# A change to a kernel

A Trainium2 kernel in raw Bass for eight cores. Each change is traced through the code before it is run; then its result is given, and at the end why.

## The inputs

From the reference program:

~~~python
kernel_name = 'mk_xattn_ffn_d1_seqx_r8_41d876'
~~~

The reference program's inputs, by name, type and shape, before any split over the cores:

~~~text
x: float32 [4, 256, 256]
ctx_1024: float32 [4, 256, 128]
L0_xattn_in_proj_w: float32 [256, 128]
L0_xattn_conv_w: float32 [256, 4]
L0_xattn_conv_b: float32 [256]
L0_xattn_x_proj_w: float32 [40, 256]
L0_xattn_dt_proj_w: float32 [256, 8]
L0_xattn_dt_proj_b: float32 [256]
L0_xattn_A_log: float32 [256, 16]
L0_xattn_D: float32 [256]
L0_ffn_wg: float32 [8, 256]
L0_ffn_gate_w: float32 [8, 256, 512]
L0_ffn_up_w: float32 [8, 256, 512]
L0_ffn_down_w: float32 [8, 512, 256]
L0_ffn_shared_gate_w: float32 [256, 512]
L0_ffn_shared_up_w: float32 [256, 512]
L0_ffn_shared_down_w: float32 [512, 256]
~~~

## The kernel

This version passes the check below. Parts that the changes do not touch are left out, as marked.

~~~python
from contextlib import ExitStack
import concourse.bass as bass
from concourse import mybir
F32 = mybir.dt.float32
F32R = mybir.dt.float32r
BF16 = mybir.dt.bfloat16
ALU = mybir.AluOpType
ACT = mybir.ActivationFunctionType
AX_X = mybir.AxisListType.X
P = 128
CORES = 8
B = 4
L = 256
OWN = 128
WIN = 2 * OWN
DM = 128
H = 256
KH = H // P
NS = 16
DR = 8
DC = 4
I = 512
IC = I // P
E = 8
EPS = 1e-5
BC = 2 * NS
R_HIGH, R_DT, R_MID, R_LOW = range(0, P, 2 * NS)
SHARED = E
NG = 4
GROUPS = NS // NG
UNITS = [(k, g) for k in range(KH) for g in range(GROUPS)]
BLOCKS = WIN // P
KINDS = 3
GATE, UP, DOWN = range(KINDS)
TAP_ORDER = [(0, 1), (0, 2), (1, 1), (0, 3), (1, 2), (1, 3)]
MAT = KH * I
EXPERTS = [SHARED] + list(range(E))
STEPS = len(EXPERTS)
RAW = 8
SPLIT = 11
BEFORE = 9
ROUND_AHEAD = 1
SPLIT_AHEAD = 1
assert IC * H == MAT and WIN == L and BLOCKS == 2
def use_order():
    order = []
    for i in range(STEPS + 2):
        if i < STEPS:
            order += [(i, GATE), (i, UP)]
        if i >= 2:
            order.append((i - 2, DOWN))
    return order
ORDER = use_order()
MATS = len(ORDER)
PLACE = {m: n for n, m in enumerate(ORDER)}
ON_VECTOR = {15, 19, 23}
C_CTX = 0
C_INW = C_CTX + DC - 1 + WIN
C_TAPS = C_INW + H
C_CONVB = C_TAPS + KH * DC
C_FIRST = C_CONVB + KH
C_XPW = C_FIRST
C_IDENT = C_XPW + KH * (P + NS)
C_SEL = C_IDENT + P
C_LIVE = C_SEL + NS
C_ALOG = C_LIVE + 1
C_D = C_ALOG + KH * NS
C_RANK = C_D + KH
C_WG = C_RANK + E
C_END = C_WG + KH * E
def build(nc, xz, xo, params, dt_w, weights, out):
    with ExitStack() as stack:
        def sb(name, shape, dt=F32):
            return stack.enter_context(nc.sbuf_tensor(name, shape, dt))
        def sem(name):
            return stack.enter_context(nc.semaphore(name))
        par = sb("par", [P, C_END])
        dtw = sb("dtw", [DR + 1, H])
        xz_sb = sb("xz_sb", [P, KH, H])
        xo_sb = sb("xo_sb", [P, H])
        w_raw = [sb(f"w_raw{i}", [P, MAT]) for i in range(RAW)]
        w_hi = [sb(f"w_hi{i}", [P, MAT], F32R) for i in range(SPLIT)]
        w_lo = [sb(f"w_lo{i}", [P, MAT], F32R) for i in range(SPLIT)]
        ctx = par[:, C_CTX:C_INW]
        in_w = par[:, C_INW:C_TAPS]
        taps = par[:, C_TAPS:C_CONVB].rearrange("p (k j) -> p k j", k=KH)
        conv_b = par[:, C_CONVB:C_FIRST]
        xp_w = par[:, C_XPW:C_IDENT].rearrange("p (k c) -> p k c", k=KH)
        ident = par[:, C_IDENT:C_SEL]
        live = par[:, C_LIVE:C_ALOG]
        a_log = par[:, C_ALOG:C_D]
        d_skip = par[:, C_D:C_RANK]
        rank = par[:, C_RANK:C_WG]
        wg = par[:, C_WG:C_END].rearrange("p (k e) -> p k e", k=KH)
        filler = sb("filler", [P, I], BF16)
        eps = sb("eps", [P, 1])
        sel = sb("sel", [P, NS], BF16)
        live_half = sb("live_half", [P, 1])
# ... lines 99 to 134 left out
        half_scale = sb("half_scale", [P, 1])
        x1 = sb("x1", [P, H])
        xc = sb("xc", [P, H])
        xc_t = sb("xc_t", [P, KH, P])
        xc_hi = sb("xc_hi", [P, KH, P], F32R)
        xc_lo = sb("xc_lo", [P, KH, P], F32R)
        small = sb("small", [P, 7])
        pick = sb("pick", [P, E])
        pick2 = sb("pick2", [P, E])
        both = sb("both", [P, E])
        wts = sb("wts", [P, E + 1])
        def flat(buf, i):
            return buf[:, :, :].rearrange("p n t -> p (n t)")[:, i * I:(i + 1) * I]
        tanh_g = [flat(decay[0], i) for i in range(2)]
        gated = [flat(decay[1], i) for i in range(2)]
        hid = [flat(state[0], i) for i in range(2)]
        hid_hi = [sb(f"hid_hi{i}", [P, IC, P], F32R) for i in range(2)]
        hid_lo = [sb(f"hid_lo{i}", [P, IC, P], F32R) for i in range(2)]
        result = sb("result", [P, H])
        ps_drive = [stack.enter_context(nc.psum_tensor(f"drives{i}", [P, 2 * I], F32)) for i in range(2)]
        bank = [ps_drive[i // 2][:, i % 2 * I:(i % 2 + 1) * I] for i in range(4)]
        bank += [stack.enter_context(nc.psum_tensor(f"bank{i}", [P, I], F32))[:, :] for i in range(4, 8)]
        ps_conv = bank[0:2]
        ps_xdbl = bank[0]
        ps_ut = bank[1].rearrange("p (k b c) -> p k b c", k=KH, b=BLOCKS)
        ps_tanh_z = bank[2][:, 0:H].rearrange("p (k t) -> p k t", k=KH)
        ps_filler = bank[3]
        ps_step = [bank[4 + k][:, 0:BLOCKS * P].rearrange("p (b c) -> p b c", b=BLOCKS) for k in range(KH)]
        ps_c = bank[4]
        ps_gt = bank[5][:, H:]
        ps_y = [bank[5], bank[6]]
        ps_bt = bank[7][:, 0:BLOCKS * NS]
        ps_delta = bank[6:8]
        ps_filler_late = bank[1]
        ps_xct = bank[2:4]
        ps_logits = bank[3][:, 0:E]
        ps_shifted = bank[3][:, 32:32 + E]
        ps_prob = bank[3][:, 64:64 + E]
        ps_rest = bank[3][:, 96:96 + E]
        ps_one1 = bank[3][:, 128:128 + E]
        ps_gate = bank[0:2]
        ps_up = bank[4:6]
        ps_hid = bank[6:8]
        ps_out = bank[2][:, 0:H]
        par_in, par2_in, dtw_in = sem("par_in"), sem("par2_in"), sem("dtw_in")
        xz_in, xo_in = sem("xz_in"), sem("xo_in")
        w_in = [sem(f"w_in{i}") for i in range(RAW)]
        out_stored = sem("out_stored")
        filler_set, eps_set, ones_set, zeros_set = sem("filler_set"), sem("eps_set"), sem("ones_set"), sem("zeros_set")
        sel_done, live_done = sem("sel_done"), sem("live_done")
        a_exp_done, a_neg_done = sem("a_exp_done"), sem("a_neg_done")
        d_half_done, diag_d_done = sem("d_half_done"), sem("diag_d_done")
        xin_done, tap0_done = sem("xin_done"), sem("tap0_done")
        taps_done = [sem(f"taps_done{k}") for k in range(KH)]
        tanh_u_done, u_done = sem("tanh_u_done"), sem("u_done")
        xdbl_done, bt_done, ut_done = sem("xdbl_done"), sem("bt_done"), sem("ut_done")
        dt_rows_done, rows_hi_done, row_rest_done, rows_done = sem("dt_rows_done"), sem("rows_hi_done"), sem("row_rest_done"), sem("rows_done")
        b_t_done, diag_b_done = sem("b_t_done"), sem("diag_b_done")
        dtp_done, abs_done, exp_done, step_w_done, ln_done = sem("dtp_done"), sem("abs_done"), sem("exp_done"), sem("step_w_done"), sem("ln_done")
        q_done, t_done, delta_done, du_done, turned_done = sem("q_done"), sem("t_done"), sem("delta_done"), sem("du_done"), sem("turned_done")
        decay_done, drive_done, scan_done, c_done = sem("decay_done"), sem("drive_done"), sem("scan_done"), sem("c_done")
        part_done, y_done = sem("part_done"), sem("y_done")
        zstats_link, zmv_done, zn_link, z_done = sem("zstats_link"), sem("zmv_done"), sem("zn_link"), sem("z_done")
        vneg_done, shift_done, tanh_z_done, gate2_done = sem("vneg_done"), sem("shift_done"), sem("tanh_z_done"), sem("gate2_done")
        root_done, lnv_done, rstd_done = sem("root_done"), sem("lnv_done"), sem("rstd_done")
        gt_done, gate_t_done = sem("gt_done"), sem("gate_t_done")
        xo_sum_done, gated_y_done, sum0_done, mean_done = sem("xo_sum_done"), sem("gated_y_done"), sem("sum0_done"), sem("mean_done")
        xc_done, xc_stats_done, mv_done, var_done = sem("xc_done"), sem("xc_stats_done"), sem("mv_done"), sem("var_done")
        xct_done, xc_hi_done, xc_lo_done, xc_t_done, x1_done = sem("xct_done"), sem("xc_hi_done"), sem("xc_lo_done"), sem("xc_t_done"), sem("x1_done")
        post_link, half_scale_done = sem("post_link"), sem("half_scale_done")
        logits_done, shifted_done, prob_done = sem("logits_done"), sem("shifted_done"), sem("prob_done")
        route_link = sem("route_link")
        one1_done, sum_done, share_done = sem("one1_done"), sem("sum_done"), sem("share_done")
        w_hi_done, lo_pool, lo_vector, mat_used = sem("w_hi_done"), sem("lo_pool"), sem("lo_vector"), sem("mat_used")
        tanh_done, gated_done, hid_done = sem("tanh_done"), sem("gated_done"), sem("hid_done")
        hidt_done, hid_hi_done, hid_lo_done = sem("hidt_done"), sem("hid_hi_done"), sem("hid_lo_done")
        result_done = sem("result_done")
        def lo_ready(n):
            if n in ON_VECTOR:
                return lo_vector, sum(m in ON_VECTOR for m in range(n + 1))
            return lo_pool, sum(m not in ON_VECTOR for m in range(n + 1))
        block = stack.enter_context(nc.Block())
        @block.sync
        def _(sp):
            sp.dma_start(par[:, 0:C_FIRST], params[:, 0:C_FIRST]).then_inc(par_in, 16)
            sp.dma_start(par[:, C_FIRST:], params[:, C_FIRST:]).then_inc(par2_in, 16)
            sp.dma_start(dtw[:, :], dt_w).then_inc(dtw_in, 16)
            sp.dma_start(xo_sb[:, :], xo).then_inc(xo_in, 16)
            for n, (i, m) in enumerate(ORDER):
                if n >= RAW:
                    sp.wait_ge(*lo_ready(n - RAW))
                sp.dma_start(w_raw[n % RAW][:, :], weights[EXPERTS[i], m]).then_inc(w_in[n % RAW], 16)
            sp.wait_ge(result_done, 1)
            sp.dma_start(out, result[:, :]).then_inc(out_stored, 16)
            sp.wait_ge(out_stored, 16)
        @block.tensor
        def _(pe):
            def keep_warm(count, bank_of=ps_filler, cols=I):
                for _ in range(count):
                    nc.tensor.matmul(bank_of[:, 0:cols], filler[:, 0:P], filler[:, 0:cols], start=True, stop=True)
            pe.wait_ge(filler_set, 1)
            keep_warm(9)
            pe.wait_ge(par_in, 16)
            for k in range(KH):
                nc.tensor.matmul(ps_conv[k][:, 0:DC - 1 + WIN], in_w[:, k * P:(k + 1) * P], ctx,
                                 start=True, stop=True).then_inc(xin_done, 1)
            for k, j in TAP_ORDER:
                pe.wait_ge(taps_done[k], j)
                keep_warm(2, cols=3 * P)
            def turn_u(k):
                for b in range(BLOCKS):
                    mm = nc.tensor.transpose(ps_ut[:, k, b, :], u2[:, k, b * P:(b + 1) * P], ident)
                mm.then_inc(ut_done, 1)
            pe.wait_ge(par2_in, 16)
            for k in range(KH):
                pe.wait_ge(u_done, k + 1)
                mm = nc.tensor.matmul(ps_xdbl[:, 0:WIN], xp_w[:, k, 0:P], u2[:, k, :], start=(k == 0), stop=(k == KH - 1))
                if k == 0:
                    turn_u(0)
            mm.then_inc(xdbl_done, 1)
            for b in range(BLOCKS):
                for k in range(KH):
                    mm = nc.tensor.matmul(ps_bt[:, b * NS:(b + 1) * NS], u2[:, k, b * P:(b + 1) * P], xp_w[:, k, P:P + NS],
                                          start=(b == 0 and k == 0), stop=(k == KH - 1), skip_group_check=True)
            mm.then_inc(bt_done, 1)
            pe.wait_ge(dt_rows_done, 1)
            pe.wait_ge(dtw_in, 16)
            for k in range(KH):
                for b in range(BLOCKS):
                    mm = nc.tensor.matmul(ps_step[k][:, b, :], dt_rows[:, b * P:(b + 1) * P], dtw[:, k * P:(k + 1) * P],
                                          start=(b == 0), stop=True, skip_group_check=True)
                mm.then_inc(dtp_done, 1)
            turn_u(1)
            def turn_delta(k):
                pe.wait_ge(delta_done, k + 1)
                for b in range(BLOCKS):
                    mm = nc.tensor.transpose(ps_delta[k][:, b * P:(b + 1) * P], delta_t[:, k, b, :], ident)
                mm.then_inc(turned_done, 1)
            def drives(u):
                k, g = UNITS[u]
# ... lines 275 to 279 left out
                for half in range(2):
                    to = ps_drive[1 - u % 2][:, half * I:(half + 1) * I].rearrange("p (n b t) -> p n b t", n=some, b=BLOCKS)
                    first = g * NG + half * some
                    for b in range(BLOCKS):
                        mm = nc.tensor.matmul(to[:, :, b, :], du_t[:, k, b, :], diag_b[:, b, first:first + some, :],
                                              start=(b == 0), stop=True, skip_group_check=True)
                mm.then_inc(drive_done, 1)
            def spread_c(u):
                k, g = UNITS[u]
                if u >= 1:
                    pe.wait_ge(part_done, u)
                for n in range(NG):
                    c = g * NG + n
                    mm = nc.tensor.matmul(ps_c[:, n * OWN:(n + 1) * OWN], sel[:, c:c + 1].to_broadcast([P, P]),
                                          rows[:, :], start=(n == 0), stop=True, skip_group_check=True)
                mm.then_inc(c_done, 1)
            def skip(k):
                nc.tensor.matmul(ps_y[k][:, 0:P], u2[:, k, OWN:], diag_d[:, k, :], start=True, stop=False,
                                 skip_group_check=True)
            def add_states(u):
                k, g = UNITS[u]
                pe.wait_ge(part_done, u + 1)
                for n in range(NG):
                    mm = nc.tensor.matmul(ps_y[k][:, 0:P], part[u % 2][:, n, :], ident, start=False,
                                          stop=(g == GROUPS - 1 and n == NG - 1), is_transpose=True, skip_group_check=True)
                mm.then_inc(y_done, 1)
            turn_delta(0)
            pe.wait_ge(rows_done, 1)
# ... lines 308 to 313 left out
            for k in range(KH):
                mm = nc.tensor.transpose(ps_gt[:, k * P:(k + 1) * P], gate2[:, k, :], ident)
            mm.then_inc(gt_done, 1)
            pe.wait_ge(du_done, KH)
            drives(1)
            pe.wait_ge(diag_d_done, 1)
            pe.wait_ge(gate_t_done, 1)
            skip(0)
            for u in range(len(UNITS)):
                if u + 2 < len(UNITS):
                    drives(u + 2)
                if u == GROUPS:
                    pe.wait_ge(decay_done, GROUPS)
                    skip(1)
                add_states(u)
                if u + 1 < len(UNITS):
                    spread_c(u + 1)
            pe.wait_ge(gated_y_done, KH)
            keep_warm(3, ps_filler_late)
            for k in range(KH):
                pe.wait_ge(xc_done, k + 1)
                nc.tensor.transpose(ps_xct[k][:, 0:P], xc[:, k * P:(k + 1) * P], ident).then_inc(xct_done, 1)
            def logits():
                pe.wait_ge(xc_t_done, KH)
                for k in range(KH):
                    mm = nc.tensor.matmul(ps_logits, xc_t[:, k, :], wg[:, k, :], start=(k == 0), stop=(k == KH - 1))
                mm.then_inc(logits_done, 1)
            def project(i, m):
                n = PLACE[i, m]
                s = n % SPLIT
                pe.wait_ge(w_hi_done, n + 1)
                out_bank = (ps_gate if m == GATE else ps_up)[i % 2]
                if i >= 2:
                    pe.wait_ge(*((gated_done, i - 1) if m == GATE else (hid_done, i - 1)))
                elif i == 1 and m == UP:
                    pe.wait_ge(x1_done, 1)
                low_terms = [(xc_lo, w_hi), (xc_hi, w_lo)]
                todo = [(x, w, k) for x, w in [(xc_hi, w_hi)] + (low_terms if n else low_terms[::-1]) for k in range(KH)]
                for t, (x, w, k) in enumerate(todo):
                    if n == 0 and w is w_hi:
                        pe.wait_ge(xc_lo_done if x is xc_lo else xc_hi_done, k + 1)
                    if w is w_lo and k == 0:
                        pe.wait_ge(*lo_ready(n))
                    mm = nc.tensor.matmul(out_bank, x[:, k, :], w[s][:, k * I:(k + 1) * I],
                                          start=(t == 0), stop=(t == len(todo) - 1))
                mm.then_inc(mat_used, 1)
            def turn(i):
                pe.wait_ge(hid_done, i + 1)
                if i >= 2:
                    pe.wait_ge(hid_lo_done, i - 1)
                else:
                    pe.wait_ge(xc_t_done, KH)
                for c in range(IC):
                    mm = nc.tensor.transpose(ps_hid[i % 2][:, c * P:(c + 1) * P], hid[i % 2][:, c * P:(c + 1) * P], ident)
                mm.then_inc(hidt_done, 1)
            def down(i):
                n = PLACE[i, DOWN]
                s = n % SPLIT
                pe.wait_ge(w_hi_done, n + 1)
                pe.wait_ge(hid_hi_done, i + 1)
                low_terms = [(hid_hi, w_lo), (hid_lo, w_hi)]
                todo = [(hid_hi, w_hi)] + (low_terms if i else low_terms[::-1])
                for a, (h, w) in enumerate(todo):
                    if w is w_lo:
                        pe.wait_ge(*lo_ready(n))
                    if h is hid_lo:
                        pe.wait_ge(hid_lo_done, i + 1)
                    for c in range(IC):
                        mm = nc.tensor.matmul(ps_out, h[i % 2][:, c, :], w[s][:, c * H:(c + 1) * H],
                                              start=(i == 0 and a == 0 and c == 0),
                                              stop=(i == STEPS - 1 and a == len(todo) - 1 and c == IC - 1),
                                              skip_group_check=True)
                mm.then_inc(mat_used, 1)
            for i in range(STEPS + 2):
                if i < STEPS:
                    project(i, GATE)
                    if i == 0:
                        logits()
                    project(i, UP)
                if 1 <= i <= STEPS:
                    turn(i - 1)
                if i >= 2:
                    down(i - 2)
        @block.scalar
        def _(act):
            act.dma_start(xz_sb[:, :, :], xz.rearrange("(k p) h -> p k h", p=P)).then_inc(xz_in, 16)
            def split_hi(n):
                act.wait_ge(w_in[n % RAW], 16 * (n // RAW + 1))
                if n >= SPLIT:
                    act.wait_ge(mat_used, n - SPLIT + 1)
                nc.scalar.copy(w_hi[n % SPLIT][:, :], w_raw[n % RAW][:, :]).then_inc(w_hi_done, 1)
            def variance_log(at):
                nc.scalar.activation(lnv[:, at], mv[:, at, 1], ACT.Ln, bias=eps[:, :]).then_inc(lnv_done, 1)
            def inverse_root(at, count):
                act.wait_ge(lnv_done, count)
                nc.scalar.activation(rstd[:, at], lnv[:, at], ACT.Exp, scale=-0.5).then_inc(rstd_done, 1)
            def tables(name):
                act.preload_act_table_set(name)
            tables("natural_log_exp_and_others")
            act.wait_ge(par_in, 16)
            for k in range(KH):
                act.wait_ge(xin_done, k + 1)
                nc.scalar.activation(conv[:, k, :], ps_conv[k][:, 0:WIN], ACT.Identity, bias=conv_b[:, k:k + 1],
                                     scale=taps[:, k, 0:1]).then_inc(tap0_done, 1)
            act.wait_ge(eps_set, 1)
            act.wait_ge(zmv_done, 1)
# ... lines 420 to 439 left out
            def step_size(k):
                act.wait_ge(dtp_done, k + 1)
                nc.scalar.activation(step_abs[:, k, :, :], ps_step[k], ACT.Abs).then_inc(abs_done, 1)
            def step_exp(k):
                act.wait_ge(abs_done, k + 1)
                nc.scalar.activation(step_e[:, k, :, :], step_abs[:, k, :, :], ACT.Exp, scale=-1.0).then_inc(exp_done, 1)
            def step_1e(k):
                act.wait_ge(exp_done, k + 1)
                nc.scalar.activation(step_w[:, k, :, :], step_e[:, k, :, :], ACT.Identity, bias=1.0).then_inc(step_w_done, 1)
            def step_log(k):
                act.wait_ge(exp_done, k + 1)
                nc.scalar.activation(step_ln[:, k, :, :], step_e[:, k, :, :], ACT.Ln, bias=1.0).then_inc(ln_done, 1)
# ... lines 452 to 467 left out
            act.wait_ge(zeros_set, 1)
            act.wait_ge(a_neg_done, 1)
            split = 0
            for u, (k, g) in enumerate(UNITS):
                act.wait_ge(turned_done, k + 1)
                decays(u)
                if u == 0:
                    act.wait_ge(gt_done, 1)
                    nc.scalar.mul(gate_t[:, :], ps_gt, 0.5).then_inc(gate_t_done, 1)
                else:
                    split_hi(split)
                    split += 1
            while split < BEFORE:
                split_hi(split)
                split += 1
            for k in range(KH):
                act.wait_ge(xct_done, k + 1)
                nc.scalar.copy(xc_hi[:, k, :], ps_xct[k][:, 0:P]).then_inc(xc_hi_done, 1)
            act.wait_ge(mv_done, 1)
            variance_log(slice(KH, KH + 1))
            inverse_root(slice(KH, KH + 1), 2)
            tables("exp_and_others")
            act.wait_ge(half_scale_done, 1)
            for i in range(STEPS + 1):
                if i < STEPS:
                    act.wait_ge(mat_used, PLACE[i, GATE] + 1)
                    if i >= 2:
                        act.wait_ge(gated_done, i - 1)
                    nc.scalar.activation(tanh_g[i % 2], ps_gate[i % 2], ACT.Tanh,
                                         scale=half_scale[:, :]).then_inc(tanh_done, 1)
                if i == 0:
                    act.wait_ge(shifted_done, 1)
                    nc.scalar.activation(ps_prob, ps_shifted, ACT.Exp).then_inc(prob_done, 1)
                for late in range(KINDS):
                    if late == 1 and i >= 1:
                        act.wait_ge(hidt_done, i)
                        if i >= 3:
                            act.wait_ge(mat_used, PLACE[i - 3, DOWN] + 1)
                        nc.scalar.copy(hid_hi[(i - 1) % 2][:, :, :],
                                       ps_hid[(i - 1) % 2].rearrange("p (c t) -> p c t", c=IC)).then_inc(hid_hi_done, 1)
                    if split < min(MATS, BEFORE + ROUND_AHEAD + KINDS * i):
                        split_hi(split)
                        split += 1
        @block.gpsimd
        def _(pool):
            nc.gpsimd.memset(filler[:, :], 1.0).then_inc(filler_set, 1)
            nc.gpsimd.memset(eps[:, :], EPS).then_inc(eps_set, 1)
            nc.gpsimd.memset(dt_rows[:, :], 1.0).then_inc(ones_set, 1)
            nc.gpsimd.memset(decay[0][:, :, 0:1], 0.0)
            nc.gpsimd.memset(decay[1][:, :, 0:1], 0.0).then_inc(zeros_set, 1)
            pool.wait_ge(par2_in, 16)
            nc.gpsimd.tensor_copy(sel[:, :], par[:, C_SEL:C_LIVE]).then_inc(sel_done, 1)
            nc.gpsimd.tensor_scalar(live_half[:, :], live, 0.5, None, ALU.mult).then_inc(live_done, 1)
            pool.wait_ge(a_exp_done, 1)
            nc.gpsimd.tensor_scalar(a_neg[:, :], a_neg[:, :], -1.0, None, ALU.mult).then_inc(a_neg_done, 1)
            y, v, c, r = rstd[:, 0:KH], neg_half_v[:, 0:KH], nr[:, 0:KH], root[:, 0:KH]
            pool.wait_ge(vneg_done, 1)
            pool.wait_ge(rstd_done, 1)
            nc.gpsimd.tensor_tensor(c, y, v, ALU.mult).then_inc(zn_link, 1)
            pool.wait_ge(zn_link, 1)
            nc.gpsimd.tensor_tensor(c, c, y, ALU.mult).then_inc(zn_link, 1)
            pool.wait_ge(zn_link, 2)
            nc.gpsimd.tensor_scalar(c, c, 1.5, None, ALU.add).then_inc(zn_link, 1)
            pool.wait_ge(zn_link, 3)
            nc.gpsimd.tensor_tensor(r, c, y, ALU.mult).then_inc(root_done, 1)
            pool.wait_ge(root_done, 1)
            nc.gpsimd.tensor_scalar(half_root[:, :], r, 0.5, None, ALU.mult).then_inc(zn_link, 1)
            pool.wait_ge(zn_link, 4)
            nc.gpsimd.tensor_tensor(shift[:, :], neg_mean[:, :], half_root[:, :], ALU.mult).then_inc(shift_done, 1)
            def b_diagonals(g):
                for b in range(BLOCKS):
                    ins = nc.gpsimd.tensor_tensor(diag_b[:, b, g * NG:(g + 1) * NG, :],
                                                  ident.unsqueeze(1).to_broadcast([P, NG, P]),
                                                  b_t[:, b, g * NG:(g + 1) * NG].unsqueeze(2).to_broadcast([P, NG, P]), ALU.mult)
                ins.then_inc(diag_b_done, 1)
            def split_lo(n):
                pool.wait_ge(w_hi_done, n + 1)
                nc.gpsimd.tensor_tensor(w_lo[n % SPLIT][:, :], w_raw[n % RAW][:, :], w_hi[n % SPLIT][:, :].bitcast(F32),
                                        ALU.subtract).then_inc(lo_pool, 1)
            nc.gpsimd.tensor_scalar(d_half[:, :], d_skip, 0.5, None, ALU.mult).then_inc(d_half_done, 1)
            pool.wait_ge(b_t_done, 1)
            b_diagonals(0)
            b_diagonals(1)
            pool.wait_ge(d_half_done, 1)
            nc.gpsimd.tensor_tensor(diag_d[:, :, :], ident.unsqueeze(1).to_broadcast([P, KH, P]),
                                    d_half[:, :].unsqueeze(2).to_broadcast([P, KH, P]), ALU.mult).then_inc(diag_d_done, 1)
            b_diagonals(2)
            b_diagonals(3)
            for n in range(MATS):
                if n not in ON_VECTOR:
                    split_lo(n)
        @block.vector
        def _(dve):
            links = {}
            def link(ins, chain):
                links[chain.name] = links.get(chain.name, 0) + 1
                ins.then_inc(chain, 1)
                dve.wait_ge(chain, links[chain.name])
            def split_lo(n):
                dve.wait_ge(w_hi_done, n + 1)
                nc.vector.tensor_tensor(w_lo[n % SPLIT][:, :], w_raw[n % RAW][:, :], w_hi[n % SPLIT][:, :].bitcast(F32),
                                        ALU.subtract).then_inc(lo_vector, 1)
            dve.wait_ge(xz_in, 16)
            for k in range(KH):
                ins = nc.vector.bn_stats(stats[:, k, :], xz_sb[:, k, :])
            link(ins, zstats_link)
            for k in range(KH):
                ins = nc.vector.bn_aggr(mv[:, k, :], stats[:, k, :])
            ins.then_inc(zmv_done, 1)
            def norm_terms():
                dve.wait_ge(zmv_done, 1)
                nc.vector.tensor_scalar(neg_mean[:, :], mv[:, 0:KH, 0], -1.0, None, ALU.mult)
                nc.vector.tensor_scalar(neg_half_v[:, 0:KH], mv[:, 0:KH, 1], EPS, -0.5, ALU.add, ALU.mult).then_inc(vneg_done, 1)
            for k, j in TAP_ORDER:
                if j == 1:
                    dve.wait_ge(tap0_done, k + 1)
                else:
                    dve.wait_ge(taps_done[k], j - 1)
                nc.vector.scalar_tensor_tensor(out=conv[:, k, :], in0=ps_conv[k][:, j:j + WIN],
# ... lines 587 to 613 left out
            def step_sum(k):
                dve.wait_ge(exp_done, k + 1)
                nc.vector.scalar_tensor_tensor(out=ps_step[k], in0=ps_step[k], scalar=0.0,
                                               in1=step_e[:, k, :, :], op0=ALU.max, op1=ALU.add).then_inc(q_done, 1)
            def step_rest(k):
                dve.wait_ge(step_w_done, k + 1)
                dve.wait_ge(q_done, k + 1)
                nc.vector.scalar_tensor_tensor(out=ps_step[k], in0=step_w[:, k, :, :], scalar=-1.0,
                                               in1=ps_step[k], op0=ALU.add, op1=ALU.subtract).then_inc(t_done, 1)
            def step_total(k):
                dve.wait_ge(ln_done, k + 1)
                dve.wait_ge(t_done, k + 1)
                nc.vector.tensor_tensor(delta_t[:, k, :, :], step_ln[:, k, :, :], ps_step[k],
                                        ALU.subtract).then_inc(delta_done, 1)
            def step_u(k):
                dve.wait_ge(ut_done, KH)
                dve.wait_ge(delta_done, k + 1)
                nc.vector.scalar_tensor_tensor(out=du_t[:, k, :, :], in0=ps_ut[:, k, :, :], scalar=0.5,
                                               in1=delta_t[:, k, :, :], op0=ALU.mult, op1=ALU.mult).then_inc(du_done, 1)
            def scan(u):
                dve.wait_ge(drive_done, u + 1)
                dve.wait_ge(decay_done, u + 1)
                nc.vector.tensor_tensor_scan(state[u % 2][:, :, :].rearrange("p n t -> p (n t)"),
                                             decay[u % 2][:, :, :].rearrange("p n t -> p (n t)"), ps_drive[1 - u % 2][:, :], 0.0,
                                             ALU.mult, ALU.add).then_inc(scan_done, 1)
            def parts(u):
                dve.wait_ge(c_done, u + 1)
                dve.wait_ge(scan_done, u + 1)
                if u >= 2:
                    dve.wait_ge(y_done, u - 1)
                nc.vector.tensor_tensor(part[u % 2][:, :, :], state[u % 2][:, :, OWN:],
                                        ps_c.rearrange("p (n t) -> p n t", n=NG), ALU.mult).then_inc(part_done, 1)
            def gated_y(k):
                at = slice(k * P, (k + 1) * P)
                dve.wait_ge(y_done, (k + 1) * GROUPS)
                nc.vector.scalar_tensor_tensor(out=ps_y[k][:, 0:P], in0=ps_y[k][:, 0:P], scalar=1.0, in1=gate_t[:, at],
                                               op0=ALU.mult, op1=ALU.mult, accum_out=y_sum[:, k:k + 1]).then_inc(gated_y_done, 1)
# ... lines 651 to 660 left out
            dve.wait_ge(zeros_set, 1)
            for u in range(len(UNITS)):
                scan(u)
                if u == GROUPS + 1:
# ... lines 665 to 670 left out
                    nc.vector.tensor_scalar(sum0[:, :], y_sum[:, 0:1], xo_sum[:, :], None, ALU.add).then_inc(sum0_done, 1)
            gated_y(1)
            dve.wait_ge(gated_y_done, KH)
            dve.wait_ge(sum0_done, 1)
            nc.vector.tensor_scalar(mean[:, :], y_sum[:, 1:2], sum0[:, :], 1.0 / H, ALU.add, ALU.mult).then_inc(mean_done, 1)
            dve.wait_ge(mean_done, 1)
            for k in range(KH):
                at = slice(k * P, (k + 1) * P)
                nc.vector.scalar_tensor_tensor(out=xc[:, at], in0=ps_y[k][:, 0:P], scalar=mean[:, :], in1=xo_sb[:, at],
                                               op0=ALU.subtract, op1=ALU.add).then_inc(xc_done, 1)
            for k in range(KH):
                dve.wait_ge(xc_done, k + 1)
                nc.vector.bn_stats(stats[:, KH + k, :], xc[:, k * P:(k + 1) * P]).then_inc(xc_stats_done, 1)
            dve.wait_ge(xc_stats_done, KH)
            nc.vector.bn_aggr(mv[:, KH, :], stats[:, KH:, :]).then_inc(mv_done, 1)
            for k in range(KH):
                dve.wait_ge(xc_hi_done, k + 1)
                nc.vector.tensor_tensor(xc_lo[:, k, :], ps_xct[k][:, 0:P], xc_hi[:, k, :].bitcast(F32),
                                        ALU.subtract).then_inc(xc_lo_done, 1)
            dve.wait_ge(mv_done, 1)
            nc.vector.tensor_scalar(neg_half_v[:, KH:KH + 1], mv[:, KH, 1:2], EPS, -0.5, ALU.add, ALU.mult).then_inc(var_done, 1)
            for k in range(KH):
                nc.vector.tensor_copy(xc_t[:, k, :], ps_xct[k][:, 0:P]).then_inc(xc_t_done, 1)
            for k in range(KH):
                at = slice(k * P, (k + 1) * P)
                ins = nc.vector.tensor_tensor(x1[:, at], ps_y[k][:, 0:P], xo_sb[:, at], ALU.add)
            ins.then_inc(x1_done, 1)
            y, v, c = rstd[:, KH:], neg_half_v[:, KH:], nr[:, KH:]
            dve.wait_ge(var_done, 1)
            dve.wait_ge(rstd_done, 2)
            link(nc.vector.tensor_scalar(c, y, v, y, ALU.mult, ALU.mult), post_link)
            nc.vector.tensor_scalar(root[:, KH:], c, 1.5, y, ALU.add, ALU.mult).then_inc(root_done, 1)
            dve.wait_ge(root_done, 2)
            nc.vector.tensor_scalar(half_scale[:, :], root[:, KH:], 0.5, None, ALU.mult).then_inc(half_scale_done, 1)
            link(nc.vector.tensor_scalar(wts[:, E:E + 1], root[:, KH:], 0.5, root[:, KH:], ALU.mult, ALU.mult), post_link)
            split = [n for n in range(MATS) if n in ON_VECTOR]
            def route(ins):
                link(ins, route_link)
            def routes():
                dve.wait_ge(logits_done, 1)
                route(nc.vector.tensor_reduce(small[:, 0:1], ps_logits, AX_X, ALU.max))
                nc.vector.tensor_scalar(ps_shifted, ps_logits, small[:, 0:1], root[:, KH:], ALU.subtract,
                                        ALU.mult).then_inc(shifted_done, 1)
                yield
                dve.wait_ge(prob_done, 1)
                route(nc.vector.scalar_tensor_tensor(out=pick[:, :], in0=ps_shifted, scalar=0.0, in1=rank,
                                                     op0=ALU.is_equal, op1=ALU.mult))
                route(nc.vector.tensor_reduce(small[:, 1:2], pick[:, :], AX_X, ALU.max))
                yield
                route(nc.vector.scalar_tensor_tensor(out=ps_rest, in0=rank, scalar=small[:, 1:2], in1=ps_prob,
                                                     op0=ALU.not_equal, op1=ALU.mult))
                route(nc.vector.tensor_reduce(small[:, 2:3], ps_rest, AX_X, ALU.max))
                nc.vector.tensor_scalar(ps_one1, rank, small[:, 1:2], None, ALU.is_equal).then_inc(one1_done, 1)
                nc.vector.tensor_scalar(small[:, 4:5], small[:, 2:3], 1.0, None, ALU.add).then_inc(sum_done, 1)
                route(nc.vector.scalar_tensor_tensor(out=pick2[:, :], in0=ps_rest, scalar=small[:, 2:3], in1=rank,
                                                     op0=ALU.is_equal, op1=ALU.mult))
                dve.wait_ge(sum_done, 1)
                nc.vector.reciprocal(small[:, 5:6], small[:, 4:5]).then_inc(share_done, 1)
                route(nc.vector.tensor_reduce(small[:, 3:4], pick2[:, :], AX_X, ALU.max))
                dve.wait_ge(share_done, 1)
                nc.vector.tensor_scalar(small[:, 6:7], small[:, 5:6], wts[:, E:E + 1], None, ALU.mult).then_inc(share_done, 1)
                dve.wait_ge(one1_done, 1)
                route(nc.vector.scalar_tensor_tensor(out=both[:, :], in0=rank, scalar=small[:, 3:4], in1=ps_one1,
                                                     op0=ALU.is_equal, op1=ALU.max))
                dve.wait_ge(share_done, 2)
                route(nc.vector.scalar_tensor_tensor(out=wts[:, 0:E], in0=both[:, :], scalar=small[:, 6:7], in1=ps_prob,
                                                     op0=ALU.mult, op1=ALU.mult))
            routing = routes()
            next(routing)
            for i in range(STEPS + 1):
                if i < STEPS:
                    dve.wait_ge(tanh_done, i + 1)
                    nc.vector.scalar_tensor_tensor(out=gated[i % 2], in0=tanh_g[i % 2], scalar=1.0, in1=ps_gate[i % 2],
                                                   op0=ALU.add, op1=ALU.mult).then_inc(gated_done, 1)
                    next(routing, None)
                    dve.wait_ge(gated_done, i + 1)
                    dve.wait_ge(mat_used, PLACE[i, UP] + 1)
                    if i >= 2:
                        dve.wait_ge(hidt_done, i - 1)
                    e = EXPERTS[i]
                    nc.vector.scalar_tensor_tensor(out=hid[i % 2], in0=gated[i % 2], scalar=wts[:, e:e + 1],
                                                   in1=ps_up[i % 2], op0=ALU.mult, op1=ALU.mult).then_inc(hid_done, 1)
                if i >= 1:
                    dve.wait_ge(hid_hi_done, i)
                    if i >= 3:
                        dve.wait_ge(mat_used, PLACE[i - 3, DOWN] + 1)
                    nc.vector.tensor_tensor(hid_lo[(i - 1) % 2][:, :, :],
                                            ps_hid[(i - 1) % 2].rearrange("p (c t) -> p c t", c=IC),
                                            hid_hi[(i - 1) % 2][:, :, :].bitcast(F32), ALU.subtract).then_inc(hid_lo_done, 1)
                if i < STEPS:
                    while split and split[0] < BEFORE + SPLIT_AHEAD + KINDS * i:
                        split_lo(split.pop(0))
            dve.wait_ge(x1_done, 1)
            dve.wait_ge(mat_used, MATS)
            nc.vector.tensor_tensor(result[:, :], ps_out, x1[:, :], ALU.add).then_inc(result_done, 1)
def kernel(x, ctx_1024, L0_xattn_in_proj_w, L0_xattn_conv_w, L0_xattn_conv_b, L0_xattn_x_proj_w,
           L0_xattn_dt_proj_w, L0_xattn_dt_proj_b, L0_xattn_A_log, L0_xattn_D, L0_ffn_wg, L0_ffn_gate_w,
           L0_ffn_up_w, L0_ffn_down_w, L0_ffn_shared_gate_w, L0_ffn_shared_up_w, L0_ffn_shared_down_w):
    import numpy as np
    import concourse.bacc as bacc
    from concourse.bass_utils import run_bass_kernel_spmd
    def halves(a):
        a = np.asarray(a).reshape(-1, P, int(np.prod(np.shape(a)[1:], dtype=int)))
        return a.transpose(1, 0, 2).reshape(P, -1)
    xp = np.zeros((H, P + NS), np.float32)
    sel = np.zeros((P, NS), np.float32)
# ... lines 777 to 783 left out
    down = np.concatenate([np.asarray(L0_ffn_down_w), np.asarray(L0_ffn_shared_down_w)[None]])
    weights = np.ascontiguousarray(
        np.stack([np.stack([halves(gate[e]), halves(up[e]), halves(down[e])]) for e in range(E + 1)]))
    dt_w = np.ascontiguousarray(np.concatenate([np.asarray(L0_xattn_dt_proj_w).T, np.asarray(L0_xattn_dt_proj_b)[None]]))
    x, ctx_1024 = np.asarray(x), np.asarray(ctx_1024)
    in_maps = []
    for core in range(CORES):
# ... lines 791 to 796 left out
        params = np.concatenate([
# ... lines 798 to 800 left out
            np.tile(np.arange(E, 0, -1, dtype=np.float32), (P, 1)), halves(np.asarray(L0_ffn_wg).T)], axis=1)
        in_maps.append({
# ... lines 803 to 805 left out
            "dt_w": dt_w,
            "weights": weights,
        })
    nc = bacc.Bacc("TRN2", target_bir_lowering=False, num_devices=CORES)
    args = [nc.dram_tensor(name, a.shape, mybir.dt.from_np(a.dtype), kind="ExternalInput").ap()
            for name, a in in_maps[0].items()]
    args.append(nc.dram_tensor("out", (OWN, H), F32, kind="ExternalOutput").ap())
    build(nc, *args)
    result = run_bass_kernel_spmd(nc, in_maps, core_ids=list(range(CORES)))
    return np.concatenate([result.results[core]["out"] for core in range(CORES)]).reshape(B, L, H)
~~~

## The check

Each version is built for the chip and then run in the instruction-level simulator with its race detector on. The run must end, and the outputs must be finite and agree with the reference within bounds. A version can fail by a data race, a semaphore race, a deadlock, NaN or inf, wrong values, a read of memory that it has not written, or a refusal by the build. The simulator fills memory that was never written with NaN and refuses most reads of bytes that still belong to an earlier tile.

## Change 1, to the kernel above

~~~diff
--- before.py
+++ after.py
@@ -37,8 +37,8 @@
 EXPERTS = [SHARED] + list(range(E))
 STEPS = len(EXPERTS)
 RAW = 8
-SPLIT = 11
-BEFORE = 9
+SPLIT = 9
+BEFORE = 8
 ROUND_AHEAD = 1
 SPLIT_AHEAD = 1
 assert IC * H == MAT and WIN == L and BLOCKS == 2
@@ -53,7 +53,10 @@
 ORDER = use_order()
 MATS = len(ORDER)
 PLACE = {m: n for n, m in enumerate(ORDER)}
-ON_VECTOR = {15, 19, 23}
+WHOLE = [n for n, (i, _) in enumerate(ORDER) if i == 0]
+SPLITS = [n for n in range(MATS) if n not in WHOLE]
+TURN = {n: j for j, n in enumerate(SPLITS)}
+ON_VECTOR = {12, 16, 20}
 C_CTX = 0
 C_INW = C_CTX + DC - 1 + WIN
 C_TAPS = C_INW + H
@@ -79,6 +82,7 @@
         xz_sb = sb("xz_sb", [P, KH, H])
         xo_sb = sb("xo_sb", [P, H])
         w_raw = [sb(f"w_raw{i}", [P, MAT]) for i in range(RAW)]
+        w_whole = [sb(f"w_whole{m}", [P, MAT]) for m in range(KINDS)]
         w_hi = [sb(f"w_hi{i}", [P, MAT], F32R) for i in range(SPLIT)]
         w_lo = [sb(f"w_lo{i}", [P, MAT], F32R) for i in range(SPLIT)]
         ctx = par[:, C_CTX:C_INW]
@@ -148,6 +152,7 @@
         tanh_g = [flat(decay[0], i) for i in range(2)]
         gated = [flat(decay[1], i) for i in range(2)]
         hid = [flat(state[0], i) for i in range(2)]
+        hid_t = sb("hid_t", [P, IC, P])
         hid_hi = [sb(f"hid_hi{i}", [P, IC, P], F32R) for i in range(2)]
         hid_lo = [sb(f"hid_lo{i}", [P, IC, P], F32R) for i in range(2)]
         result = sb("result", [P, H])
@@ -179,6 +184,7 @@
         par_in, par2_in, dtw_in = sem("par_in"), sem("par2_in"), sem("dtw_in")
         xz_in, xo_in = sem("xz_in"), sem("xo_in")
         w_in = [sem(f"w_in{i}") for i in range(RAW)]
+        whole_in = [sem(f"whole_in{m}") for m in range(KINDS)]
         out_stored = sem("out_stored")
         filler_set, eps_set, ones_set, zeros_set = sem("filler_set"), sem("eps_set"), sem("ones_set"), sem("zeros_set")
         sel_done, live_done = sem("sel_done"), sem("live_done")
@@ -207,12 +213,12 @@
         one1_done, sum_done, share_done = sem("one1_done"), sem("sum_done"), sem("share_done")
         w_hi_done, lo_pool, lo_vector, mat_used = sem("w_hi_done"), sem("lo_pool"), sem("lo_vector"), sem("mat_used")
         tanh_done, gated_done, hid_done = sem("tanh_done"), sem("gated_done"), sem("hid_done")
-        hidt_done, hid_hi_done, hid_lo_done = sem("hidt_done"), sem("hid_hi_done"), sem("hid_lo_done")
+        hidt_done, hid_t_done, hid_hi_done, hid_lo_done = sem("hidt_done"), sem("hid_t_done"), sem("hid_hi_done"), sem("hid_lo_done")
         result_done = sem("result_done")
-        def lo_ready(n):
-            if n in ON_VECTOR:
-                return lo_vector, sum(m in ON_VECTOR for m in range(n + 1))
-            return lo_pool, sum(m not in ON_VECTOR for m in range(n + 1))
+        def lo_ready(j):
+            if j in ON_VECTOR:
+                return lo_vector, sum(m in ON_VECTOR for m in range(j + 1))
+            return lo_pool, sum(m not in ON_VECTOR for m in range(j + 1))
         block = stack.enter_context(nc.Block())
         @block.sync
         def _(sp):
@@ -221,9 +227,13 @@
             sp.dma_start(dtw[:, :], dt_w).then_inc(dtw_in, 16)
             sp.dma_start(xo_sb[:, :], xo).then_inc(xo_in, 16)
             for n, (i, m) in enumerate(ORDER):
-                if n >= RAW:
-                    sp.wait_ge(*lo_ready(n - RAW))
-                sp.dma_start(w_raw[n % RAW][:, :], weights[EXPERTS[i], m]).then_inc(w_in[n % RAW], 16)
+                if i == 0:
+                    sp.dma_start(w_whole[m][:, :], weights[EXPERTS[i], m]).then_inc(whole_in[m], 16)
+                    continue
+                j = TURN[n]
+                if j >= RAW:
+                    sp.wait_ge(*lo_ready(j - RAW))
+                sp.dma_start(w_raw[j % RAW][:, :], weights[EXPERTS[i], m]).then_inc(w_in[j % RAW], 16)
             sp.wait_ge(result_done, 1)
             sp.dma_start(out, result[:, :]).then_inc(out_stored, 16)
             sp.wait_ge(out_stored, 16)
@@ -338,61 +348,77 @@
                 for k in range(KH):
                     mm = nc.tensor.matmul(ps_logits, xc_t[:, k, :], wg[:, k, :], start=(k == 0), stop=(k == KH - 1))
                 mm.then_inc(logits_done, 1)
+            def project_whole(m):
+                pe.wait_ge(whole_in[m], 16)
+                for k in range(KH):
+                    pe.wait_ge(xc_t_done, k + 1)
+                    mm = nc.tensor.matmul((ps_gate if m == GATE else ps_up)[0], xc_t[:, k, :], w_whole[m][:, k * I:(k + 1) * I],
+                                          start=(k == 0), stop=(k == KH - 1))
+                mm.then_inc(mat_used, 1)
             def project(i, m):
-                n = PLACE[i, m]
-                s = n % SPLIT
-                pe.wait_ge(w_hi_done, n + 1)
+                j = TURN[PLACE[i, m]]
+                s = j % SPLIT
+                pe.wait_ge(w_hi_done, j + 1)
                 out_bank = (ps_gate if m == GATE else ps_up)[i % 2]
                 if i >= 2:
                     pe.wait_ge(*((gated_done, i - 1) if m == GATE else (hid_done, i - 1)))
                 elif i == 1 and m == UP:
                     pe.wait_ge(x1_done, 1)
-                low_terms = [(xc_lo, w_hi), (xc_hi, w_lo)]
-                todo = [(x, w, k) for x, w in [(xc_hi, w_hi)] + (low_terms if n else low_terms[::-1]) for k in range(KH)]
+                todo = [(x, w, k) for x, w in [(xc_hi, w_hi), (xc_lo, w_hi), (xc_hi, w_lo)] for k in range(KH)]
                 for t, (x, w, k) in enumerate(todo):
-                    if n == 0 and w is w_hi:
+                    if i == 1 and m == GATE and w is w_hi:
                         pe.wait_ge(xc_lo_done if x is xc_lo else xc_hi_done, k + 1)
                     if w is w_lo and k == 0:
-                        pe.wait_ge(*lo_ready(n))
+                        pe.wait_ge(*lo_ready(j))
                     mm = nc.tensor.matmul(out_bank, x[:, k, :], w[s][:, k * I:(k + 1) * I],
                                           start=(t == 0), stop=(t == len(todo) - 1))
                 mm.then_inc(mat_used, 1)
             def turn(i):
                 pe.wait_ge(hid_done, i + 1)
-                if i >= 2:
-                    pe.wait_ge(hid_lo_done, i - 1)
+                if i >= 3:
+                    pe.wait_ge(hid_lo_done, i - 2)
+                elif i == 2:
+                    pe.wait_ge(hid_t_done, 1)
                 else:
                     pe.wait_ge(xc_t_done, KH)
                 for c in range(IC):
                     mm = nc.tensor.transpose(ps_hid[i % 2][:, c * P:(c + 1) * P], hid[i % 2][:, c * P:(c + 1) * P], ident)
                 mm.then_inc(hidt_done, 1)
+            def down_whole():
+                pe.wait_ge(whole_in[DOWN], 16)
+                pe.wait_ge(hid_t_done, 1)
+                for c in range(IC):
+                    mm = nc.tensor.matmul(ps_out, hid_t[:, c, :], w_whole[DOWN][:, c * H:(c + 1) * H],
+                                          start=(c == 0), stop=False, skip_group_check=True)
+                mm.then_inc(mat_used, 1)
             def down(i):
-                n = PLACE[i, DOWN]
-                s = n % SPLIT
-                pe.wait_ge(w_hi_done, n + 1)
-                pe.wait_ge(hid_hi_done, i + 1)
-                low_terms = [(hid_hi, w_lo), (hid_lo, w_hi)]
-                todo = [(hid_hi, w_hi)] + (low_terms if i else low_terms[::-1])
+                j = TURN[PLACE[i, DOWN]]
+                s = j % SPLIT
+                pe.wait_ge(w_hi_done, j + 1)
+                pe.wait_ge(hid_hi_done, i)
+                todo = [(hid_hi, w_hi), (hid_hi, w_lo), (hid_lo, w_hi)]
                 for a, (h, w) in enumerate(todo):
                     if w is w_lo:
-                        pe.wait_ge(*lo_ready(n))
+                        pe.wait_ge(*lo_ready(j))
                     if h is hid_lo:
-                        pe.wait_ge(hid_lo_done, i + 1)
+                        pe.wait_ge(hid_lo_done, i)
                     for c in range(IC):
-                        mm = nc.tensor.matmul(ps_out, h[i % 2][:, c, :], w[s][:, c * H:(c + 1) * H],
-                                              start=(i == 0 and a == 0 and c == 0),
+                        mm = nc.tensor.matmul(ps_out, h[i % 2][:, c, :], w[s][:, c * H:(c + 1) * H], start=False,
                                               stop=(i == STEPS - 1 and a == len(todo) - 1 and c == IC - 1),
                                               skip_group_check=True)
                 mm.then_inc(mat_used, 1)
-            for i in range(STEPS + 2):
+            project_whole(GATE)
+            logits()
+            project_whole(UP)
+            for i in range(1, STEPS + 2):
                 if i < STEPS:
                     project(i, GATE)
-                    if i == 0:
-                        logits()
                     project(i, UP)
-                if 1 <= i <= STEPS:
+                if i <= STEPS:
                     turn(i - 1)
-                if i >= 2:
+                if i == 2:
+                    down_whole()
+                elif i > 2:
                     down(i - 2)
         @block.scalar
         def _(act):
@@ -400,7 +426,7 @@
             def split_hi(n):
                 act.wait_ge(w_in[n % RAW], 16 * (n // RAW + 1))
                 if n >= SPLIT:
-                    act.wait_ge(mat_used, n - SPLIT + 1)
+                    act.wait_ge(mat_used, SPLITS[n - SPLIT] + 1)
                 nc.scalar.copy(w_hi[n % SPLIT][:, :], w_raw[n % RAW][:, :]).then_inc(w_hi_done, 1)
             def variance_log(at):
                 nc.scalar.activation(lnv[:, at], mv[:, at, 1], ACT.Ln, bias=eps[:, :]).then_inc(lnv_done, 1)
@@ -481,7 +507,7 @@
                 split_hi(split)
                 split += 1
             for k in range(KH):
-                act.wait_ge(xct_done, k + 1)
+                act.wait_ge(xc_t_done, k + 1)
                 nc.scalar.copy(xc_hi[:, k, :], ps_xct[k][:, 0:P]).then_inc(xc_hi_done, 1)
             act.wait_ge(mv_done, 1)
             variance_log(slice(KH, KH + 1))
@@ -501,11 +527,12 @@
                 for late in range(KINDS):
                     if late == 1 and i >= 1:
                         act.wait_ge(hidt_done, i)
-                        if i >= 3:
+                        if i >= 4:
                             act.wait_ge(mat_used, PLACE[i - 3, DOWN] + 1)
-                        nc.scalar.copy(hid_hi[(i - 1) % 2][:, :, :],
-                                       ps_hid[(i - 1) % 2].rearrange("p (c t) -> p c t", c=IC)).then_inc(hid_hi_done, 1)
-                    if split < min(MATS, BEFORE + ROUND_AHEAD + KINDS * i):
+                        to, ready = (hid_t, hid_t_done) if i == 1 else (hid_hi[(i - 1) % 2], hid_hi_done)
+                        nc.scalar.copy(to[:, :, :],
+                                       ps_hid[(i - 1) % 2].rearrange("p (c t) -> p c t", c=IC)).then_inc(ready, 1)
+                    if split < min(len(SPLITS), BEFORE + ROUND_AHEAD + KINDS * i):
                         split_hi(split)
                         split += 1
         @block.gpsimd
@@ -553,9 +580,9 @@
                                     d_half[:, :].unsqueeze(2).to_broadcast([P, KH, P]), ALU.mult).then_inc(diag_d_done, 1)
             b_diagonals(2)
             b_diagonals(3)
-            for n in range(MATS):
-                if n not in ON_VECTOR:
-                    split_lo(n)
+            for j in range(len(SPLITS)):
+                if j not in ON_VECTOR:
+                    split_lo(j)
         @block.vector
         def _(dve):
             links = {}
@@ -684,13 +711,14 @@
             dve.wait_ge(xc_stats_done, KH)
             nc.vector.bn_aggr(mv[:, KH, :], stats[:, KH:, :]).then_inc(mv_done, 1)
             for k in range(KH):
+                dve.wait_ge(xct_done, k + 1)
+                nc.vector.tensor_copy(xc_t[:, k, :], ps_xct[k][:, 0:P]).then_inc(xc_t_done, 1)
+            for k in range(KH):
                 dve.wait_ge(xc_hi_done, k + 1)
                 nc.vector.tensor_tensor(xc_lo[:, k, :], ps_xct[k][:, 0:P], xc_hi[:, k, :].bitcast(F32),
                                         ALU.subtract).then_inc(xc_lo_done, 1)
             dve.wait_ge(mv_done, 1)
             nc.vector.tensor_scalar(neg_half_v[:, KH:KH + 1], mv[:, KH, 1:2], EPS, -0.5, ALU.add, ALU.mult).then_inc(var_done, 1)
-            for k in range(KH):
-                nc.vector.tensor_copy(xc_t[:, k, :], ps_xct[k][:, 0:P]).then_inc(xc_t_done, 1)
             for k in range(KH):
                 at = slice(k * P, (k + 1) * P)
                 ins = nc.vector.tensor_tensor(x1[:, at], ps_y[k][:, 0:P], xo_sb[:, at], ALU.add)
@@ -703,7 +731,7 @@
             dve.wait_ge(root_done, 2)
             nc.vector.tensor_scalar(half_scale[:, :], root[:, KH:], 0.5, None, ALU.mult).then_inc(half_scale_done, 1)
             link(nc.vector.tensor_scalar(wts[:, E:E + 1], root[:, KH:], 0.5, root[:, KH:], ALU.mult, ALU.mult), post_link)
-            split = [n for n in range(MATS) if n in ON_VECTOR]
+            split = sorted(ON_VECTOR)
             def route(ins):
                 link(ins, route_link)
             def routes():
@@ -750,9 +778,9 @@
                     e = EXPERTS[i]
                     nc.vector.scalar_tensor_tensor(out=hid[i % 2], in0=gated[i % 2], scalar=wts[:, e:e + 1],
                                                    in1=ps_up[i % 2], op0=ALU.mult, op1=ALU.mult).then_inc(hid_done, 1)
-                if i >= 1:
-                    dve.wait_ge(hid_hi_done, i)
-                    if i >= 3:
+                if i >= 2:
+                    dve.wait_ge(hid_hi_done, i - 1)
+                    if i >= 4:
                         dve.wait_ge(mat_used, PLACE[i - 3, DOWN] + 1)
                     nc.vector.tensor_tensor(hid_lo[(i - 1) % 2][:, :, :],
                                             ps_hid[(i - 1) % 2].rearrange("p (c t) -> p c t", c=IC),
~~~

### Trace

1. The diff, in order.
- Constants: `SPLIT` 11 to 9, `BEFORE` 9 to 8, new `WHOLE`, `SPLITS`, `TURN`, and `ON_VECTOR` becomes {12, 16, 20}.
- Buffers: three `w_whole` and one `hid_t`. Semaphores: `whole_in[0..2]` and `hid_t_done`.
- `lo_ready` and the SP loads are indexed by j. Expert step 0 is loaded into `w_whole`.
- PE: `project_whole` and `down_whole` are new. `project`, `turn` and `down` use j and shifted counts. `logits()` sits between the two whole projections.
- ACT: `split_hi` waits on `SPLITS[n - SPLIT] + 1`. The `xc_hi` copy waits on `xc_t_done` instead of `xct_done`. The first hid copy goes to `hid_t`.
- Pool: loops over j.
- DVE: the `xc_t` copies move ahead of `xc_lo`, `split` comes from the sorted set, and `hid_lo` starts at i = 2.

2. Space. One weight buffer is 1024 * 4 = 4 KiB per partition. Before: 8 + 22 = 30 buffers, 120 KiB. After: 8 + 3 + 18 = 29 buffers, 116 KiB, plus `hid_t` at 2 KiB. The sum shrinks by 2 KiB.

3. Numbering. `ORDER` places 0G=0, 0U=1, 1G=2, 1U=3, 2G=4, 2U=5, 0D=6, 3G=7, 3U=8, 1D=9, 4G=10, and so on to 26. `WHOLE` is [0, 1, 6] and `SPLITS` has 24 entries. `TURN` gives 2→0, 3→1, 4→2, 5→3, 7→4, and n−3 from there on. PE increments `mat_used` in the order whole G (1), whole U (2), 1G (3), 1U (4), 2G (5), 2U (6), `down_whole` (7), 3G (8), 3U (9), `down(1)` (10). That equals `PLACE` + 1 everywhere, so the waits on `mat_used` keep their meaning.

4. Do 9 slots with a limit of 9 + 3i deadlock ACT?
- ACT splits 0 to 6 in the units loop and 7 in the while loop. At i = 0 it does split 8 in slot 8, with no `mat_used` wait. Its load waits on `lo_ready(0)`, which Pool reaches from `w_hi_done` 1.
- i = 1: split 9 needs `mat_used` 3, already waited for before the tanh. Then `hidt_done` 1, split 10 needs 4, and split 11 needs 5, which is `project(2, GATE)` with `gated_done` 1.
- i = 2: split 12 needs 6 (`hid_done` 1). Split 13 needs 8, which is `project(3, GATE)` behind `turn(1)` and `down_whole`; these need `hid_done` 2 and `hid_t_done` 1, both from i = 1 work. Split 14 needs 9.
- i = 4: split 18 needs 13, `down(2)`. It needs `hid_done` 4 for `turn(3)`, `hid_hi_done` 2 and `hid_lo_done` 2, all reachable from ACT and DVE trip 3.
- i = 5, last splits: 21 needs 16, 22 needs 17, 23 needs 18. 21 rests on `hid_done` 5 and `hid_lo_done` 3 from DVE trip 4.
- DVE does 12, 16 and 20 at the ends of trips 2, 3 and 4, where ACT reaches `w_hi_done` 13, 17 and 21 in the same trips. No cycle appears.

5. Reuse of `w_raw`, `w_hi`, `w_lo`. The load of j waits for the low part of j − 8, which itself waited on `w_hi_done`. `w_lo[j % 9]` is written after `w_hi_done` j + 1, which ACT signals only after `mat_used` covers the old user. `w_whole` is written once, each under its own semaphore, and PE waits for 16. These orders hold.

6. Hid path. `turn(2)` overwrites `ps_hid[0]` (bank 6), read only by the `hid_t` copy, and waits on `hid_t_done` 1. `turn(3)` waits on `hid_lo_done` 1, the reader of bank 7. `hid_hi[1]` is first reused at ACT i = 4, with `mat_used` 10 = `down(1)`. `hid_hi[0]` is first used for step 2 at i = 3 and needs no earlier wait. `down_whole` starts the bank 2 group with `start=(c == 0)`, and the later `down(i)` use `start=False`, so accumulation is kept. By then `project(1, GATE)` has waited on `xc_hi_done` and `xc_lo_done`, so bank 2's `ps_xct[0]` readers are finished.

7. The moved transposed copies. `ps_xct = bank[2:4]`. DVE copies bank 2 and signals `xc_t_done` 1, then copies bank 3 and signals 2. ACT reads bank 2 after 1 and bank 3 after 2. DVE reads bank 2 for `xc_lo` after `xc_hi_done` 1, and bank 3 after `xc_hi_done` 2. ACT and DVE therefore never meet in one bank here.

8. Does PE also stay out of bank 3 until those readers finish? `ps_logits = bank[3][:, 0:E]`, while `ps_xct[1][:, 0:P]` is `bank[3][:, 0:128]`: the same bank and overlapping columns 0 to 7. `logits()` waits only on `pe.wait_ge(xc_t_done, KH)`.
- Before the change, `xc_t_done` 2 came from copies issued after `xc_lo`, and `project(0, GATE)` waited on `xc_hi_done` 2 and `xc_lo_done` 2 ahead of `logits()`. Both readers of bank 3 were finished.
- After the change, the PE stream is the transposes, `project_whole(GATE)` (waits `whole_in[GATE]` and `xc_t_done` 1, 2), then `logits()`. Neither wait names `xc_hi_done` or `xc_lo_done`. The first PE wait on them is in `project(1, GATE)`, after `logits()`.
- Once `xc_t_done` is 2, ACT may run `nc.scalar.copy(xc_hi[:, 1, :], ps_xct[1][:, 0:P])` and later DVE reads `ps_xct[1]` for `xc_lo`. PE meanwhile runs two gate matmuls and writes `ps_logits`.

9. Could another path close it? `mat_used` 1 is awaited by ACT, not by PE, and comes after the `xc_hi` copy in ACT's stream. DVE waits for `logits_done` only after `xc_lo`. Nothing flows from the bank 3 readers to PE before `logits()`. The write after read is unordered for both readers, and the Trainium skill's page "PSUM — Partial Sum Buffer" states that two engines on the same bank and quadrant at once collide, even at different columns. If the logits landed first, `xc_hi` or `xc_lo` columns 0 to 7 would also be built from logits.

10. Remaining places. `project_whole(UP)` writes bank 4, whose `ps_c` reads ended before `gated_y(1)`. `project(1, UP)` writes bank 5 after `x1_done`. `turn(0)` writes bank 6, behind that same wait. The fp32 `xc_t`, `w_whole`, `hid_t` matmuls match in dtype on both operands.

11. Forecast. The slot counts, `mat_used` arithmetic and hid path hold. The bank 3 write by `logits()` against the ACT and DVE reads of `ps_xct[1]` has no ordering on any schedule. Wrong values are possible behind it, but the race detector should meet the unordered access first.

Verdict before the run: it fails with a data race (chance of passing: 4 in 100).

### Result

The version failed with a data race.

~~~text
PsumBankConflict: PSUM bank conflict (core 0): PE WRITE(drives1) and the earlier Activation READ(drives1) both use PSUM bank 3, partitions 0-31, and nothing orders them: the earlier instruction is Activation instruction #64 and engine PE is only synchronized with Activation instructions through #60.
Prior Instruction I-778 : ACT TensorCopy wait:S[xc_t_done]>=2 out=[dt.float32r@xc_hi_set+128:[[256, 128], [1, 128]]] in=[dt.float32@drives1_set+512:[[1024, 128], [1, 128]]]  update:S[xc_hi_done]++1
Current Instruction I-319 :  PE Matmult wait:S[xc_t_done]>=2 out=[dt.float32@drives1_set+512:[[1024, 128], [1, 8]]] in=[dt.float32@par_set+1000:[[1016, 128], [1, 8]], dt.float32@xc_t_set:[[256, 128], [1, 128]]] start_tensor_calc=True stop_tensor_calc=False tile_size=(128, 128) tile_position=(0, 0) 
~~~

## Trying a fix

Step 8 found this fault: I-319 is the write of `ps_logits`, I-778 the `xc_hi` copy from `ps_xct[1]`, both in bank 3. A wait on `xc_lo_done` at `KH` covers both readers, since each `xc_lo` subtraction first waits on `xc_hi_done`.

~~~diff
--- before.py
+++ after.py
@@ -346,4 +346,5 @@
             def logits():
                 pe.wait_ge(xc_t_done, KH)
+                pe.wait_ge(xc_lo_done, KH)
                 for k in range(KH):
                     mm = nc.tensor.matmul(ps_logits, xc_t[:, k, :], wg[:, k, :], start=(k == 0), stop=(k == KH - 1))
~~~

`logits()` now starts after the DVE reads of bank 3 and, through `xc_hi_done`, after the ACT reads. Neither reader needs `logits_done`, so no cycle arises. Bank 2 is already guarded by `project(1, GATE)` before `down_whole`, and bank 6 by `x1_done` before `turn(0)`. The main risk left is a second fault that this stop hid, in the shifted counts of the hid path or the slot reuse; the recount of those finds none. Chance of passing: 90 in 100.

The patched version passed the check.

The run confirms that the added wait orders the bank 3 readers before `ps_logits` and brings no deadlock; no second fault showed, though the patched version was not run on a chip. The patch cures the fault. PE runs in order, so the wait also holds back `project_whole(UP)`, which writes only bank 4: its overlap with the `xc_hi` and `xc_lo` work is given up. The printed code shows no other place to mend.

## Why change 1 failed

The rule comes from the message and the Trainium skill's page "PSUM — Partial Sum Buffer": two engines on one bank and quadrant need an order, reads included. In the passing kernel, `project(0, GATE)` awaited `xc_hi_done` and `xc_lo_done` up to 2 before `logits()`, and `xc_t` was copied after `xc_lo`.

On a chip nothing prevents the overlap. By the PSUM page it would raise `PSUM_COLLISION` and spoil the read, and logits landing first would corrupt `xc_hi` or `xc_lo`. Whether the real timing overlaps was not run.

The trace in hindsight. Step 8 decided it, and step 9 closed the other paths from the bank 3 readers to PE. The DVE `xc_lo` read, also named in step 8, is a second reader open to the same write; the message does not report it, and the patched version orders it by `xc_lo_done`. The patched version leaves the 9 slots, the `mat_used` counts and the hid path of steps 3 to 6 as they were, so its pass supports those closings in the simulator.

To carry over. When a copy out of a PSUM bank is moved ahead of the bank's other readers, or a block that waited for them is replaced, check that the next PE write to that bank is still ordered, directly or through another semaphore, after every reader in the quadrants it writes, even where it touches only a few columns.
